# A change to a kernel

A Trainium2 kernel in raw Bass. Each change is traced through the code before it is run; then its result is given, and at the end why.

## The inputs

From the reference program:

~~~python
kernel_name = 'mk_flamingo_gated_d4_seqx_r4_9e7516'
~~~

The reference program's inputs, by name, type and shape:

~~~text
x: float32 [8, 112, 1024]
ctx_4096: float32 [8, 375, 1024]
g_xattn: float32 [4]
g_ffn: float32 [4]
L0_xattn_Wq: float32 [1536, 1024]
L0_xattn_Wk: float32 [384, 1024]
L0_xattn_Wv: float32 [384, 1024]
L0_xattn_Wo: float32 [1024, 1536]
L0_ffn_qweight: int8 [1024, 1024]
L0_ffn_wparams: float32 [1024]
L0_ffn_bias: float32 [1024]
L1_xattn_Wq: float32 [1024, 1024]
L1_xattn_bq: float32 [1024]
L1_xattn_Wk: float32 [1024, 1024]
L1_xattn_bk: float32 [1024]
L1_ffn_Wq: float32 [64, 1024]
L1_ffn_Wr: float32 [48, 64]
L1_ffn_aux_keys: float32 [256, 64]
L1_ffn_aux_values: float32 [256, 1024]
L1_ffn_Wvd: float32 [64, 1024]
L1_ffn_Wvu: float32 [1024, 64]
L1_ffn_Wu1: float32 [256, 1024]
L1_ffn_bu1: float32 [256]
L1_ffn_Wu2: float32 [1, 256]
L1_ffn_bu2: float32 [1]
L1_ffn_gate_w1: float32 []
L1_ffn_gate_bias: float32 []
L1_ffn_log_rel: float32 [256]
L2_xattn_Wq: float32 [1024, 1024]
L2_xattn_Wk: float32 [1024, 256]
L2_xattn_Wv: float32 [1024, 256]
L2_xattn_Wo: float32 [1024, 1024]
L2_ffn_w_gate_up: float32 [8192, 1024]
L2_ffn_w_down: float32 [1024, 4096]
L3_xattn_affine_w: float32 [16]
L3_xattn_affine_b: float32 [1]
L3_ffn_gate_w: float32 [8, 1024]
L3_ffn_lora_A: float32 [8, 64, 1024]
L3_ffn_lora_B: float32 [8, 1024, 64]
~~~

## The kernel

This version passes the check below. Parts that the changes do not touch are left out, as marked.

~~~python
from contextlib import ExitStack
import concourse.bass as bass
from concourse import mybir
F32 = mybir.dt.float32
BF16 = mybir.dt.bfloat16
FP8 = mybir.dt.float8e4
I8 = mybir.dt.int8
U32 = mybir.dt.uint32
ALU = mybir.AluOpType
ACT = mybir.ActivationFunctionType
AX = mybir.AxisListType.X
B, Q, D = 8, 112, 1024
CTX = 375
P = 128
KC = D // P
PAIRS = B // 2
# ... lines 17 to 21 left out
class Banks:
    def __init__(self, nc, ctx):
        self.tile = [ctx.enter_context(nc.psum_tensor(f"bank{k}", [P, 512], F32)) for k in range(8)]
        self.full = [ctx.enter_context(nc.semaphore(f"bank_full{k}")) for k in range(8)]
        self.free = [ctx.enter_context(nc.semaphore(f"bank_free{k}")) for k in range(8)]
        self.used = [0] * 8
class Turns:
    def __init__(self, banks, order, rounds):
        self.banks, self.at, self.per = banks, {}, [0] * 8
        for name, k in order:
            self.at[name] = (k, self.per[k])
            self.per[k] += 1
        self.start = list(banks.used)
        for k in range(8):
            banks.used[k] += rounds * self.per[k]
    def tile(self, name):
        return self.banks.tile[self.at[name][0]]
    def full(self, name):
        return self.banks.full[self.at[name][0]]
    def free(self, name):
        return self.banks.free[self.at[name][0]]
    def count(self, name, turn):
        k, n = self.at[name]
        return turn * self.per[k] + (self.start[k] + n + 1)
class Scope:
    def __init__(self, nc, ctx, stage):
        self.nc, self.ctx, self.stage = nc, ctx, stage
        self.sems = []
        ctx.callback(self.clear)
    def sb(self, name, shape, dt=F32):
        return self.ctx.enter_context(self.nc.sbuf_tensor(f"{self.stage}_{name}", shape, dt))
    def sem(self, name):
        self.sems.append(self.nc.alloc_semaphore(f"{self.stage}_{name}"))
        return self.sems[-1]
# ... lines 56 to 59 left out
class Consts:
    def __init__(self, nc, ctx):
        s = Scope(nc, ctx, "const")
        self.ident = s.sb("ident", [P, P])
        self.identb = s.sb("identb", [P, P], BF16)
        self.gates = s.sb("gates", [P, 8])
def rows(v, n):
    return v.rearrange("(a d) -> a d", a=1).broadcast_to([n, v.shape[0]])
def fold(w):
    return w.rearrange("(k p) n -> p k n", p=P)
def setup(nc, C, banks, g_xattn, g_ffn, masks):
    with ExitStack() as ctx:
# ... lines 72 to 88 left out
        def _(pe):
            for k in range(8):
                pe.sem_inc(banks.free[k], 1)
def stream_x(sp, x, x_in, x_out, x_loaded, x_done, x_stored):
    for s in range(2):
        sp.dma_start(x[:, s, :], x_in[s]).then_inc(x_loaded[s], 16)
    def store(b, p, s):
        sp.wait_ge(x_done, b + 1)
        sp.dma_start(x_out[b], x[:, s, :]).then_inc(x_stored[s], 16)
        sp.wait_ge(x_stored[s], p * 16 + 16)
    with sp.Fori(0, PAIRS - 1) as p:
        for s in range(2):
            store(p * 2 + s, p, s)
            sp.dma_start(x[:, s, :], x_in[p * 2 + (s + 2)]).then_inc(x_loaded[s], 16)
    for s in range(2):
        store(B - 2 + s, PAIRS - 1, s)
class Norm:
    def __init__(self, s, n):
        self.stats = s.sb("ln_stats", [Q, n, 2, 6])
        self.mv = s.sb("ln_mv", [Q, n, 2])
        self.std = s.sb("ln_std", [Q, n, 1])
        self.rstd = s.sb("ln_rstd", [Q, n, 1])
        self.var_ready = s.sem("var_ready")
        self.std_ready = s.sem("std_ready")
# ... lines 113 to 121 left out
        act.activation(self.std[:, i, :], self.std[:, i, :], ACT.Sqrt).then_inc(self.std_ready, 1)
    def scale(self, dve, x, z, i, b):
        dve.wait_ge(self.std_ready, b + 1)
# ... lines 125 to 130 stand in the diff
    dve.scalar_tensor_tensor(out=out, in0=rest, scalar=-(n + 1.0), in1=out, op0=ALU.mult, op1=ALU.add)
    dve.drain()
# ... lines 133 to 136 left out
def quantised_ffn(nc, C, banks, gate, x_in, x_out, qweightT, wparams, bias):
    QMAX = 127.0
    with ExitStack() as ctx:
        s_ = Scope(nc, ctx, "qffn")
# ... lines 141 to 143 left out
        bi = s_.sb("bias", [Q, D])
# ... lines 145 to 160 left out
        turns = Turns(banks, [(("T", s), s) for s in range(2)]
# ... lines 162 to 164 left out
        def _(sp):
            sp.dma_start(w8[:].bitcast(U32), fold(qweightT)).then_inc(w_loaded, 16)
            sp.dma_start(wp[:], rows(wparams, Q)).then_inc(rows_loaded, 16)
            sp.dma_start(bi[:], rows(bias, Q)).then_inc(rows_loaded, 16)
            stream_x(sp, x, x_in, x_out, x_loaded, x_done, x_stored)
        @block.vector
        def _(dve):
            dve.wait_ge(w_loaded, 16)
            dve.tensor_copy(w[:, 0:KC // 2, :], w8[:, 0:KC // 2, :]).then_inc(w_cast, 1)
            with dve.Fori(0, PAIRS) as p:
# ... lines 175 to 188 left out
                for s in range(2):
                    dve.drain()
                    dve.tensor_scalar(q[:, s, :], z[:, s, :], MAGIC, QMAX, ALU.subtract, ALU.min).then_inc(q_ready, 1)
# ... lines 192 to 233 left out
        def _(pool):
            pool.wait_ge(rows_loaded, 32)
            gp = C.gates[0:Q, gate:gate + 1]
# ... lines 237 to 246 left out
def turn_rows(pe, C, turns, src, name, s, p, n=2):
# ... lines 248 to 261 left out
def project(pe, turns, lhsT, w, name, s, p, n=2):
    for h in range(n):
        t = (name, s, h)
        pe.wait_ge(turns.free(t), turns.count(t, p))
        for k in range(w.shape[1]):
# ... lines 267 to 273 stand in the diff
        wq, wk = s_.sb("wq", [P, KC, D]), s_.sb("wk", [P, KC, D])
        bq, bk = s_.sb("bq", [Q, D]), s_.sb("bk", [P, KC])
        x, z = s_.sb("x", [Q, 2, D]), s_.sb("z", [Q, 2, D])
        zT, qT, tT = (s_.sb(n, [P, 2, KC, Q]) for n in ("zT", "qT", "tT"))
        q, t_ = s_.sb("q", [Q, 2, D]), z
        cT, cN = s_.sb("ctxT", [P, 2, KC, CTX]), s_.sb("ctx", [CT, 2, CTILES, D])
# ... lines 280 to 285 stand in the diff
        x_stored = [s_.sem(f"x_stored{i}") for i in range(2)]
        ctx_loaded = [s_.sem(f"ctx_loaded{i}") for i in range(2)]
# ... lines 288 to 296 left out
        turns = Turns(banks, order, PAIRS)
        block = ctx.enter_context(nc.Block())
        @block.sync
        def _(sp):
            sp.dma_start(wq[:], fold(A["L1_xattn_WqT"])).then_inc(wq_loaded, 16)
            sp.dma_start(wk[:], fold(A["L1_xattn_Wk"])).then_inc(wk_loaded, 16)
            stream_x(sp, x, x_in, x_out, x_loaded, x_done, x_stored)
        @block.gpsimd
        def _(pool):
            pool.dma_start(bq[:], rows(A["L1_xattn_bq"], Q)).then_inc(b_loaded, 16)
# ... lines 307 to 312 stand in the diff
        @block.tensor
        def _(pe):
# ... lines 315 to 317 left out
            with pe.Fori(0, PAIRS) as p:
# ... lines 319 to 333 left out
                for s in range(2):
                    t = ("S", s, 0)
                    pe.wait_ge(tT_ready, p * 2 + (s + 1))
                    pe.wait_ge(ctx_loaded[s], p * 32 + 32)
# ... lines 338 to 361 left out
        def _(act):
            with act.Fori(0, PAIRS) as p:
                for s in range(2):
# ... lines 365 to 372 stand in the diff
                    t = ("S", s, 0)
                    act.wait_ge(max_ready, p * 2 + (s + 1))
                    act.activation(pr[:, s, :], turns.tile(t)[0:Q, 0:CTX], ACT.Exp, bias=nmax[:, s, :], scale=SCALE,
# ... lines 376 to 385 stand in the diff
                    dve.wait_ge(x_loaded[s], p * 16 + 16)
                    norm.statistics(dve, x[:, s, :], s)
# ... lines 388 to 393 stand in the diff
                        dve.wait_ge(turns.full(t), turns.count(t, p))
# ... lines 395 to 400 stand in the diff
                        dve.tensor_copy(t_[:, s, h * 512:(h + 1) * 512], turns.tile(t)[0:Q, :]).then_inc(turns.free(t), 1)
                    dve.drain().then_inc(t_ready, 1)
                for s in range(2):
# ... lines 404 to 408 left out
                    dve.tensor_tensor(total[:, s, :], nmax[:, s, :], qbk[:, s, :], ALU.subtract)
                    dve.drain()
                    dve.tensor_scalar(nmax[:, s, :], total[:, s, :], qbk[:, s, :], SCALE, ALU.add, ALU.mult).then_inc(max_ready, 1)
                for s in range(2):
# ... lines 413 to 419 left out
                    dve.tensor_scalar(coef[:, s, :], coef[:, s, :], C.gates[0:Q, gate:gate + 1], None, ALU.mult)
# ... lines 421 to 430 left out
def memory_ffn(nc, C, banks, gate, x_in, x_out, A):
    BOT, RDIM, NSLOT, HU = 64, 48, 256, 256
    TAU_LOW, TAU_HIGH, EARLY_EXIT = 0.5, 2.0, 0.05
    with ExitStack() as ctx:
        s_ = Scope(nc, ctx, "mem")
# ... lines 436 to 463 left out
        prep = Turns(banks, [("lsum", 0), ("rk", 1), ("av", 2)], 1)
        turns = Turns(banks, [(("zT", s, h), 2 * s + h) for s in range(2) for h in range(2)]
# ... lines 466 to 475 left out
        def _(sp):
            with sp.Fori(0, PAIRS) as p:
                for s in range(2):
                    sp.wait_ge(pre_free[s], p + 1)
                    sp.dma_start(x[:, s, :], x_in[p * 2 + s]).then_inc(pre_loaded[s], 16)
            for s in range(2):
                sp.wait_ge(pre_free[s], PAIRS + 1)
            stream_x(sp, x, x_in, x_out, x_loaded, x_done, x_stored)
# ... lines 484 to 554 left out
        def _(act):
# ... lines 556 to 561 left out
            with act.Fori(0, PAIRS) as p:
                act.wait_ge(pre_var, p + 1)
                act.activation(log_var[:], var_z[:], ACT.Ln, bias=1.0).then_inc(pre_log, 1)
            with act.Fori(0, PAIRS) as p:
# ... lines 566 to 573 left out
                for c in range(2):
                    act.activation(hidT[:, c, :], turns.tile("hid")[:, c * 2 * Q:(c + 1) * 2 * Q], ACT.Gelu_apprx_tanh,
                                   bias=bu1[:, c:c + 1])
# ... lines 577 to 581 left out
                for s in range(2):
                    act.wait_ge(max_ready, p * 2 + (s + 1))
                    act.activation(w[:, s, :], attn[:, s, :], ACT.Exp, bias=nmax[:, s:s + 1], accum_out=rsum[:, s:s + 1])
                    act.drain().then_inc(w_ready, 1)
                act.activation(log_var[:], var_z[:], ACT.Ln, bias=1.0)
                act.wait_ge(turns.full("learned"), turns.count("learned", p))
                act.activation(learned[:], turns.tile("learned")[0:Q, 0:2], ACT.Sigmoid, bias=bu2[:]).then_inc(turns.free("learned"), 1)
                act.drain().then_inc(sig_ready, 1)
                act.wait_ge(un_ready, p + 1)
                act.activation(coef[:], unsure[:], ACT.Sigmoid, bias=gbias[:], scale=gw1[:]).then_inc(gate_ready, 1)
# ... lines 592 to 595 left out
        def _(dve):
            for s in range(2):
                dve.sem_inc(pre_free[s], 1)
# ... lines 599 to 617 left out
            dve.sem_inc(lsum_ready, 1)
            dve.wait_ge(prep.full("lsum"), prep.count("lsum", 0))
            dve.tensor_scalar(rmean[:], prep.tile("lsum")[0:Q, 0:1], 1.0 / (B * Q), 1e-6, ALU.mult, ALU.add)\
# ... lines 621 to 624 left out
            gc = C.gates[0:Q, gate:gate + 1]
            with dve.Fori(0, PAIRS) as p:
# ... lines 627 to 636 left out
                for s in range(2):
# ... lines 638 to 646 left out
                    dve.match_replace(left[:, s, :], best[:, s, :], route[:, s, :], -3e38)
# ... lines 648 to 667 left out
                dve.tensor_scalar(unsure[:], unsure[:], TAU_LOW, 1.0 / (TAU_HIGH - TAU_LOW), ALU.subtract, ALU.mult)
# ... lines 669 to 686 left out
def experts_ffn(nc, C, banks, gate, x_in, x_out, A):
    NE, RANK = 8, 64
    R = NE * RANK
    with ExitStack() as ctx:
        s_ = Scope(nc, ctx, "moe")
# ... lines 692 to 695 left out
        place, placef = s_.sb("place", [Q, 2, 8], U32), s_.sb("placef", [Q, 2, 8])
# ... lines 697 to 705 left out
        turns = Turns(banks, [(("zT", s, i), 4 * s + i) for s in range(2) for i in range(2)]
                      + [((n, s), 4 * s + i) for n, i in (("gate", 2), ("h", 3)) for s in range(2)]
# ... lines 708 to 712 left out
        def _(sp):
            stream_x(sp, x, x_in, x_out, x_loaded, x_done, x_stored)
# ... lines 715 to 721 left out
        def _(pe):
            pe.wait_ge(w_loaded, 16 * len(weights))
            with pe.Fori(0, PAIRS) as p:
# ... lines 725 to 727 left out
                for s in range(2):
                    pe.wait_ge(zT_ready, p * 2 + (s + 1))
                    for name, w, n in (("gate", gT, NE), ("h", aT, R)):
# ... lines 731 to 742 left out
        def _(act):
            with act.Fori(0, PAIRS) as p:
# ... lines 745 to 748 left out
                for s in range(2):
                    t = ("gate", s)
                    act.wait_ge(max_ready, p * 2 + (s + 1))
                    act.activation(prob[:, s, :], turns.tile(t)[0:Q, 0:NE], ACT.Exp, bias=nmax[:, s:s + 1]).then_inc(turns.free(t), 1)
# ... lines 753 to 756 left out
        def _(dve):
            dve.wait_ge(numbered, 1)
            gc = C.gates[0:Q, gate:gate + 1]
            with dve.Fori(0, PAIRS) as p:
# ... lines 761 to 765 left out
                for s in range(2):
                    t = ("gate", s)
                    dve.wait_ge(turns.full(t), turns.count(t, p))
                    dve.tensor_reduce(nmax[:, s:s + 1], turns.tile(t)[0:Q, 0:NE], AX, ALU.max, negate=True).then_inc(max_ready, 1)
                for s in range(2):
# ... lines 771 to 779 left out
                    dve.max_index(place[:, s, :], best[:, s, :], prob[:, s, :])
# ... lines 781 to 794 left out
                    dve.tensor_tensor(h[:, s, :].rearrange("q (e r) -> q e r", e=NE),
                                      turns.tile(t)[0:Q, :].rearrange("q (e r) -> q e r", e=NE),
                                      w8[:, s, :].unsqueeze(2).broadcast_to([Q, NE, RANK]), ALU.mult).then_inc(turns.free(t), 1)
# ... lines 798 to 805 left out
def latent_attention(nc, C, banks, gate, x_in, x_out, A, nearest):
# ... lines 807 to 813 left out
    with ExitStack() as ctx:
        s_ = Scope(nc, ctx, "latent")
# ... lines 816 to 820 left out
        q, qT = s_.sb("q", [Q, DQ]), s_.sb("qT", [HD, H, Q])
        pr, pT = s_.sb("probs", [Q, 2, S]), s_.sb("probsT", [P, 2, 4, Q])
# ... lines 823 to 838 stand in the diff
            s_.sem(n) for n in ("max_ready", "probs_ready", "pT_ready", "heads_done", "o_ready", "oT_ready", "y_ready", "x_done"))
        groups = ([("v", i) for i in range(CTILES)] + [("zT", 0, i) for i in range(2)] + [("v", 3)]
# ... lines 841 to 850 left out
        turns = Turns(banks, order, B)
        block = ctx.enter_context(nc.Block())
        @block.sync
        def _(sp):
            def load_x(b, s):
                sp.dma_start(x[:, s, :], x_in[b]).then_inc(x_loaded[s], 16)
# ... lines 857 to 866 stand in the diff
                    load_x(p * 2 + s, s)
# ... lines 868 to 879 stand in the diff
            pool.dma_start(wo[:], fold(A["L0_xattn_WoT"])).then_inc(wo_loaded, 16)
            with pool.Fori(0, PAIRS) as p:
# ... lines 882 to 885 left out
        def _(pe):
# ... lines 887 to 892 left out
            def sequence(b):
                pe.wait_ge(ctx_loaded, b * 16 + 16)
# ... lines 895 to 951 left out
                pe.wait_ge(wo_loaded, 16)
                for i in range(2):
# ... lines 954 to 995 stand in the diff
                              turns.tile(("qT", i))[0:HD, 0:4 * Q].rearrange("p (j q) -> p j q", j=4))
                        act.drain().then_inc(qT_ready, 1)
                    for h in range(H):
                        t = ("S", h)
                        act.wait_ge(max_ready, b * H + (h + 1))
                        if h >= 2:
                            act.wait_ge(turns.full(("pT", h - 2)), turns.count(("pT", h - 2), b))
# ... lines 1003 to 1011 stand in the diff
                    act.drain().then_inc(oT_ready, 1)
                    for i in range(2):
                        empty(("y", i), y[:, i * 512:(i + 1) * 512], turns.tile(("y", i))[0:Q, :],
                              scale=C.gates[0:Q, gate:gate + 1])
                    act.drain().then_inc(y_ready, 1)
                    act.wait_ge(x_done, b + 1)
                    act.dma_start(x_out[b], x[:, s, :]).then_inc(x_stored[s], 16)
# ... lines 1019 to 1050 stand in the diff
                            t = ("S", h)
                            dve.wait_ge(turns.full(t), turns.count(t, b))
                            dve.tensor_reduce(nmax[:, h:h + 1], turns.tile(t)[0:Q, 0:S], AX, ALU.max, negate=True)\
# ... lines 1054 to 1068 left out
                        if h >= 0 and h % G == G - 1:
# ... lines 1070 to 1074 left out
                            dve.tensor_tensor(o[:, g * G * HD:(g + 1) * G * HD].rearrange("q (h d) -> q h d", h=G),
                                              turns.tile(t)[0:Q, 0:G * HD].rearrange("q (h d) -> q h d", h=G),
                                              rsum[:, g * G:(g + 1) * G].unsqueeze(2).broadcast_to([Q, G, HD]), ALU.mult)\
                               .then_inc(turns.free(t), 1)
                            dve.drain().then_inc(o_ready, 1)
def grouped_attention(nc, C, banks, gate, x_in, x_out, A, wall, scales, codes):
# ... lines 1081 to 1083 left out
    with ExitStack() as ctx:
        s_ = Scope(nc, ctx, "grouped")
# ... lines 1086 to 1104 left out
        ctx_loaded = [s_.sem(f"ctx_loaded{i}") for i in range(2)]
# ... lines 1106 to 1125 left out
        turns = Turns(banks, order, B)
# ... lines 1127 to 1130 left out
        def every(eng, sequence):
            with eng.Fori(0, PAIRS - 1) as p:
# ... lines 1133 to 1137 left out
        def _(sp):
            sp.dma_start(wk[:], fold(A["L2_xattn_Wk"])).then_inc(wkv_loaded, 16)
            sp.dma_start(cT[:, 0], A["ctxT"][0].rearrange("(k p) n -> p k n", p=P)).then_inc(ctx_loaded[0], 16)
            sp.dma_start(wv[:], fold(A["L2_xattn_Wv"])).then_inc(wkv_loaded, 16)
            for s in range(2):
                sp.dma_start(x[:, s, :], x_in[s]).then_inc(x_loaded[s], 16)
            sp.dma_start(wq[:], fold(A["L2_xattn_Wq"])).then_inc(wq_loaded, 16)
            sp.dma_start(cT[:, 1], A["ctxT"][1].rearrange("(k p) n -> p k n", p=P)).then_inc(ctx_loaded[1], 16)
            sp.dma_start(wo[:], fold(A["L2_xattn_Wo"])).then_inc(wo_loaded, 16)
            def sequence(p, s, last):
                for n in range(3):
                    slot, turn, u = unit(p, s, n)
                    sp.wait_ge(code_ready, p * 6 + (3 * s + n + 1))
                    sp.dma_start(codes[u], code[:, slot, :].bitcast(U32)).then_inc(code_stored[slot], 16)
                    sp.dma_start(scales[u], scale[:, slot, :]).then_inc(code_stored[slot], 16)
                more = not isinstance(p, int)
                if more:
                    sp.wait_ge(ctx_free[s], p + 1)
                    sp.dma_start(cT[:, s], A["ctxT"][p * 2 + (s + 2)].rearrange("(k p) n -> p k n", p=P)).then_inc(ctx_loaded[s], 16)
                sp.wait_ge(x_done, p * 2 + (s + 1))
                sp.dma_start(x_out[p * 2 + s], x[:, s, :]).then_inc(x_stored[s], 16)
                sp.wait_ge(x_stored[s], p * 16 + 16)
                if more:
                    sp.dma_start(x[:, s, :], x_in[p * 2 + (s + 2)]).then_inc(x_loaded[s], 16)
# ... lines 1162 to 1165 left out
        def _(pe):
# ... lines 1167 to 1181 left out
            with pe.Fori(0, PAIRS) as p:
                for s in range(2):
                    b = p * 2 + s
                    pe.wait_ge(ctx_loaded[s], p * 16 + 16)
# ... lines 1186 to 1244 left out
        def _(act):
            for i in range(2):
                act.sem_inc(code_stored[i], 32)
            norm.root(act, 0, 0)
            def sequence(p, s, last):
                b = p * 2 + s
                def coded(n, first, last):
                    slot, turn, _ = unit(p, s, n)
                    if first == 0:
                        act.wait_ge(code_stored[slot], turn * 32 + 32)
                    for i in range(first, last):
                        t = ("w", n, i)
                        act.wait_ge(turns.full(t), turns.count(t, b))
                        act.sem_inc(passed, 1)
                        o = code[:, slot, :].rearrange("p (k i c) -> p k i c", i=4, c=P)[:, :, i, :] if n < 2 else \
                            code[:, slot, i * D:(i + 1) * D].rearrange("p (k c) -> p k c", c=P)
# ... lines 1261 to 1284 left out
                act.sem_inc(ctx_free[s], 1)
# ... lines 1286 to 1301 left out
                for m in range(QUADS + 2):
                    if m < QUADS:
                        for j in range(4):
# ... lines 1305 to 1309 left out
                            act.activation(pr[:, m % 3, j, :], turns.tile(t)[0:Q, 0:CTX], ACT.Exp, bias=nmax[:, m, j:j + 1],
# ... lines 1311 to 1321 left out
        def _(pool):
            for i in range(2):
                pool.dma_start(raw[:, i], wall[i]).then_inc(raw_loaded[i], 16)
            def sequence(p, s, last):
                b = p * 2 + s
                for n in range(3):
# ... lines 1328 to 1330 left out
                    slot, _, u = unit(p + after // 6, after // 3 % 2, after % 3)
                    pool.wait_ge(raw_free, p * 6 + (3 * s + n + 1))
                    pool.dma_start(raw[:, slot], wall[u]).then_inc(raw_loaded[slot], 16)
                for m in range(QUADS):
                    pool.wait_ge(sum_ready, b * QUADS + (m + 1))
                    pool.sem_inc(passed, 1)
# ... lines 1337 to 1341 left out
        def _(dve):
            def rounding(p, s, n):
                slot, turn, _ = unit(p, s, n)
                m = 4 if n < 2 else 1
                sc, rs = scale[:, slot, 0:m], rscale[:, slot, 0:m]
                dve.wait_ge(raw_loaded[slot], turn * 16 + 16)
                dve.wait_ge(code_stored[slot], turn * 32 + 32)
                dve.tensor_reduce(sc, raw[:, slot, :].rearrange("p (r w) -> p r w", r=m), AX, ALU.max, apply_absolute_value=True)
# ... lines 1350 to 1355 left out
                for i in range(4):
                    v = raw[:, slot, i * D:(i + 1) * D]
                    dve.tensor_scalar(v, v, rscale[:, slot, i % m:i % m + 1], MAGIC, ALU.mult, ALU.add)
                dve.drain()
                for i in range(4):
# ... lines 1361 to 1363 left out
                    op = dve.tensor_scalar(rounded[:, i % 2, :], raw[:, slot, i * D:(i + 1) * D], MAGIC, 7.0, ALU.subtract, ALU.min)
# ... lines 1365 to 1373 left out
            def sequence(p, s, last):
# ... lines 1375 to 1402 left out
                for i in range(2):
# ... lines 1404 to 1406 left out
                    dve.scalar_tensor_tensor(out=x[:, s, c], in0=turns.tile(t)[0:Q, :], scalar=C.gates[0:Q, gate:gate + 1],
# ... lines 1408 to 1410 left out
def hadamard_ffn(nc, C, banks, gate, x_in, x_out, A, scales, codes):
# ... lines 1412 to 1414 left out
    with ExitStack() as ctx:
        s_ = Scope(nc, ctx, "ffn")
# ... lines 1417 to 1450 left out
        def _(sp):
# ... lines 1452 to 1457 left out
            sp.dma_start(wd[:].bitcast(U32), codes[16:24].rearrange("u p w -> p u w")).then_inc(w_loaded, 16)
            stream_x(sp, x, x_in, x_out, x_loaded, x_done, x_stored)
        @block.tensor
        def _(pe):
# ... lines 1462 to 1469 left out
            with pe.Fori(0, PAIRS) as p:
# ... lines 1471 to 1484 left out
                for j in range(16):
                    for name, u0 in (("g", 0), ("u", 8)):
                        t = (name, j)
                        pe.wait_ge(turns.free(t), turns.count(t, p))
                        pe.sem_inc(passed, 1)
# ... lines 1490 to 1505 left out
                for s in range(2):
# ... lines 1507 to 1515 left out
                    for i in range(2):
                        t = ("y", s, i)
                        pe.wait_ge(turns.free(t), turns.count(t, p))
                        pe.sem_inc(passed, 1)
# ... lines 1520 to 1524 left out
        def _(act):
            for i in range(2):
                t = ("sd", i)
                act.wait_ge(prep.full(t), prep.count(t, 0))
                act.activation(sdb[:, i * 512:(i + 1) * 512], prep.tile(t)[0:Q, :], ACT.Copy,
                               scale=C.gates[0:Q, gate:gate + 1]).then_inc(prep.free(t), 1)
# ... lines 1531 to 1576 left out
        def _(dve):
            dve.wait_ge(w_loaded, 16 * 8)
            dve.wait_ge(sdb_ready, 1)
            def integers(dst, src, m, scale, rscale, unit):
# ... lines 1581 to 1592 left out
                return dve.tensor_scalar(dst, src, MAGIC, 7.0, ALU.subtract, ALU.min)
            with dve.Fori(0, PAIRS) as p:
# ... lines 1595 to 1603 left out
                both = sxb[:].unsqueeze(1).broadcast_to([P, 2, N2])
# ... lines 1605 to 1620 left out
                for s in range(2):
                    for i in range(8):
# ... lines 1623 to 1630 left out
                        dve.tensor_tensor(o[:, :, 1], a[:, :, 0], t1, ALU.subtract).then_inc(turns.free(t), 1)
                    dve.drain().then_inc(sum_ready, 1)
                    for k in range(1, 5):
                        src, dst = (ha, hb) if k % 2 else (hb, ha)
                        (a, b), (c, d) = half(src[:], k), half(dst[:], k)
                        if k > 1:
                            dve.drain()
                            dve.wait_ge(diff_ready, (p * 2 + s) * 4 + (k - 1))
                            dve.sem_inc(sum_ready, 1)
                        sa, sb, sc = (v[:].rearrange("q (m two c) -> q m two c", two=2, c=P << k) for v in (src, src, dst))
                        dve.tensor_tensor(sc[:, :, 0], sa[:, :, 0], sb[:, :, 1], ALU.add)
                        for l in range(1 << k):
                            dve.tensor_tensor(d[:, :, l, SPLIT:P], a[:, :, l, SPLIT:P], b[:, :, l, SPLIT:P], ALU.subtract)
# ... lines 1644 to 1659 left out
def gather_points(nc, C, banks, gate, x_in, x_out, A, nearest):
    K, R, AR = 16, Q // 16, KC * Q // 16
    U = 2 * K
    with ExitStack() as ctx:
        s_ = Scope(nc, ctx, "points")
# ... lines 1665 to 1667 left out
        bias, count, eights = s_.sb("bias", [P, 1]), s_.sb("count", [P, 1]), s_.sb("eights", [P, KC])
        idx = s_.sb("idx", [P, 2, KC, K], U32)
# ... lines 1670 to 1690 left out
        for u in range(U + 2):
# ... lines 1692 to 1697 left out
            if u >= 2 and (u - 2) % 4 == 3:
                steps.append(("turn", (u - 2) // 4))
# ... lines 1700 to 1712 left out
        turns = Turns(banks, order, PAIRS)
        block = ctx.enter_context(nc.Block())
        @block.sync
        def _(sp):
            sp.dma_start(wcol[:], A["L3_xattn_affine_w"]).then_inc(consts_loaded, 16)
            sp.dma_start(sel[:], A["row_mask"]).then_inc(consts_loaded, 16)
            sp.dma_start(bias[:], rows(A["L3_xattn_affine_b"], P)).then_inc(consts_loaded, 16)
            sp.dma_start(count[:], A["count"]).then_inc(consts_loaded, 16)
            sp.dma_start(eights[:], rows(A["eights"], P)).then_inc(consts_loaded, 16)
            for s in range(2):
                sp.dma_start(x[:, s, :], x_in[s]).then_inc(x_loaded[s], 16)
            def sequence(p, s):
# ... lines 1725 to 1731 left out
                sp.dma_start(x_out[b], x[:, s, :]).then_inc(x_stored[s], 16)
                sp.wait_ge(x_stored[s], p * 16 + 16)
            with sp.Fori(0, PAIRS - 1) as p:
                for s in range(2):
                    sequence(p, s)
                    sp.dma_start(x[:, s, :], x_in[p * 2 + (s + 2)]).then_inc(x_loaded[s], 16)
# ... lines 1738 to 1740 left out
        def _(pool):
            with pool.Fori(0, PAIRS) as p:
                for s in range(2):
                    pool.wait_ge(idx_used, p * 2 + (s + 1))
                    pool.dma_start(idx[:, s], nearest[p * 2 + s]).then_inc(idx_loaded[s], 16)
        @block.tensor
        def _(pe):
            pe.wait_ge(wsel_ready, 1)
            with pe.Fori(0, PAIRS) as p:
                for name, i in steps:
                    if name == "spread":
# ... lines 1752 to 1754 left out
                        for h in range(2):
                            t = (name, i, h)
                            pe.wait_ge(turns.free(t), turns.count(t, p))
                            for j in range(4):
                                mm = pe.matmul(turns.tile(t)[:, j * P:(j + 1) * P], lob[:, s, 4 * h + j, k:k + 1].broadcast_to([P, P]),
# ... lines 1760 to 1779 left out
                    elif name == "turn":
# ... lines 1781 to 1783 left out
                        pe.sem_inc(passed, 1)
# ... lines 1785 to 1797 left out
        def _(act):
            with act.Fori(0, PAIRS) as p:
                norm.root(act, 0, p * 2)
                for name, i in steps:
# ... lines 1802 to 1811 left out
                    elif name == "turn":
# ... lines 1813 to 1819 left out
        def _(dve):
            dve.sem_inc(idx_used, 2)
            dve.wait_ge(consts_loaded, 80)
            dve.tensor_scalar(wsel[:], sel[:], wcol[:], None, ALU.mult).then_inc(wsel_ready, 1)
            def indices(p, s):
                dve.wait_ge(idx_loaded[s], p * 16 + 16)
                dve.tensor_copy(point[:, s], idx[:, s]).then_inc(idx_used, 1)
                dve.drain()
                dve.tensor_scalar(hi[:, s], point[:, s], 63.5, 1.0 / P, ALU.subtract, ALU.mult)
                dve.drain()
                dve.tensor_scalar(hi[:, s], hi[:, s], MAGIC, MAGIC, ALU.add, ALU.subtract)
# ... lines 1831 to 1833 left out
                dve.tensor_tensor(mask[:, s].rearrange("p t k a -> p (t k) a"),
                                  hi[:, s].rearrange("p t k -> p (t k)").unsqueeze(2).broadcast_to([P, KC * K, KC]),
                                  eights[:].unsqueeze(1).broadcast_to([P, KC * K, KC]), ALU.is_equal)
            def points(p, s):
                norm.scale(dve, x[:, s, :], z[:, s, :], s, p * 2 + s).then_inc(z_ready, 1)
            def split(p, s):
                t = ("table", s)
                dve.wait_ge(turns.full(t), turns.count(t, p))
                dve.tensor_scalar(table[:, s], turns.tile(t)[:, 0:AR], bias[:], None, ALU.add).then_inc(turns.free(t), 1)
# ... lines 1843 to 1845 left out
                dve.tensor_tensor(rest[:, s], table[:, s], part[0][:, s], ALU.subtract)
# ... lines 1847 to 1849 left out
                dve.tensor_tensor(part[2][:, s], rest[:, s], part[1][:, s], ALU.subtract)
                dve.drain().then_inc(table_ready, 1)
            def keep(p, i):
                t, s, k = ("look", i), i // K, i % K
                dve.wait_ge(turns.full(t), turns.count(t, p))
                dve.tensor_tensor(kept[:, i % 2], turns.tile(t)[:, 0:KC * AR].rearrange("p (t a r) -> p t a r", t=KC, a=KC),
                                  mask[:, s, :, k, :].unsqueeze(3).broadcast_to([P, KC, KC, R]), ALU.mult).then_inc(turns.free(t), 1)
# ... lines 1857 to 1859 left out
            def update(p, s):
                for h in range(2):
# ... lines 1862 to 1864 left out
                    op = dve.scalar_tensor_tensor(out=xs, in0=turns.tile(t)[0:Q, :].rearrange("f (j q) -> f j q", j=4),
                                                  scalar=C.gates[0:Q, gate:gate + 1], in1=xs, op0=ALU.mult, op1=ALU.add)
                    op.then_inc(turns.free(t), 1)
                dve.drain().then_inc(x_done, 1)
            with dve.Fori(0, PAIRS) as p:
# ... lines 1870 to 1873 left out
                points(p, 0)
                split(p, 0)
                for i in range(U + 1):
# ... lines 1877 to 1879 left out
                    if i == 8:
                        points(p, 1)
# ... lines 1882 to 1898 left out
def layout(a):
# ... lines 1900 to 1910 left out
    out["planes"] = a["ctx_4096"][:, 0:2].reshape(B, 2 * D)
    out["points"] = a["ctx_4096"][:, 0:2].reshape(B, 2, KC, P).transpose(0, 3, 1, 2)
# ... lines 1913 to 1931 left out
def program(nc, A, x_in, x_out, only=None):
    with ExitStack() as ctx:
        banks = Banks(nc, ctx)
        C = Consts(nc, ctx)
        setup(nc, C, banks, A["g_xattn"], A["g_ffn"], A)
        def dram(name, shape, dt=F32):
            return nc.dram_tensor(name, shape, dt, kind="Internal").ap()
        stages = {
# ... lines 1940 to 1946 stand in the diff
            "knn": lambda i, o: gather_points(nc, C, banks, 3, i, o, A, idx),
            "moe": lambda i, o: experts_ffn(nc, C, banks, 7, i, o, A),
        }
        idx = dram("nearest", (B, P, KC, 16), U32)
        scales, codes = dram("scales", (24, P, 4)), dram("codes", (24, P, 1024), U32)
        if only:
            idx = A["nearest_in"] if only == "knn" else idx
            if only == "ffn":
                scales, codes = A["scales_in"], A["codes_in"]
            stages[only](x_in, x_out)
            return
        now = x_in
        for n, (name, stage) in enumerate(stages.items()):
            then = x_out if n == len(stages) - 1 else dram(f"x_after_{name}", (B, Q, D))
            stage(now, then)
            now = then
def kernel(**inputs):
# ... lines 1964 to 1968 left out
    A = {n: nc.dram_tensor(n, v.shape, mybir.dt.from_np(v.dtype), kind="ExternalInput").ap() for n, v in arrays.items()}
    out = nc.dram_tensor("x_final", (B, Q, D), F32, kind="ExternalOutput").ap()
    program(nc, A, A["x"], out)
    return run_bass_kernel_spmd(nc, [arrays], core_ids=[0]).results[0]["x_final"]
~~~

## The check

Each version is built for the chip and then run in the instruction-level simulator with its race detector on. The run must end, and the outputs must be finite and agree with the reference within bounds. A version can fail by a data race, a semaphore race, a deadlock, NaN or inf, wrong values, a read of memory that it has not written, or a refusal by the build. The simulator fills memory that was never written with NaN and refuses most reads of bytes that still belong to an earlier tile.

## Change 1, to the kernel above

~~~diff
--- before.py
+++ after.py
@@ -125,6 +125,65 @@
         dve.reciprocal(self.rstd[:, i, :], self.std[:, i, :])
         dve.drain()
         return dve.tensor_scalar(z, x, self.mv[:, i, 0:1], self.rstd[:, i, :], ALU.subtract, ALU.mult)
+class Nearest:
+    def __init__(self, s, tiles, slots, ranks, A):
+        self.tiles, self.slots, self.ranks, self.A = tiles, slots, ranks, A
+        n = len(tiles)
+        self.xy, self.here = s.sb("xy", [P, slots, 2, D]), s.sb("here", [P, slots, 2, KC])
+        self.near, self.far = s.sb("near", [P, slots, D]), s.sb("far", [P, slots, D])
+        self.top, self.rank = s.sb("top", [P, 2, 8]), s.sb("rank", [P, n, 2, 8], U32)
+        self.xy_loaded = [s.sem(f"xy_loaded{i}") for i in range(slots)]
+        self.xy_free, self.here_ready, self.sq_ready, self.sq_free, self.rank_ready, self.rank_stored = (
+            s.sem(n) for n in ("xy_free", "here_ready", "sq_ready", "sq_free", "rank_ready", "rank_stored"))
+    def credits(self, dve):
+        dve.sem_inc(self.xy_free, self.slots)
+        dve.sem_inc(self.sq_free, self.slots)
+        dve.sem_inc(self.rank_stored, 16)
+    def load(self, sp, b, slot):
+        sp.wait_ge(self.xy_free, b + 1)
+        sp.dma_start(self.xy[:, slot], self.A["planes"][b].rearrange("(a n) -> a n", a=1).broadcast_to([P, 2 * D])
+                     .rearrange("p (c n) -> p c n", c=2)).then_inc(self.xy_loaded[slot], 16)
+        sp.dma_start(self.here[:, slot], self.A["points"][b]).then_inc(self.xy_loaded[slot], 16)
+    def begin(self, dve, b, slot, turn):
+        dve.wait_ge(self.xy_loaded[slot], turn * 32 + 32)
+        dve.tensor_scalar(self.here[:, slot], self.here[:, slot], -1.0, None, ALU.mult).then_inc(self.here_ready, 1)
+    def squares(self, act, b, slot, i):
+        n, t = len(self.tiles), self.tiles[i]
+        k = (slot * n + i) % self.slots
+        if i == 0:
+            act.wait_ge(self.here_ready, b + 1)
+        act.wait_ge(self.sq_free, b * n + (i + 1))
+        act.activation(self.near[:, k], self.xy[:, slot, 0], ACT.Square, bias=self.here[:, slot, 0, t:t + 1])
+        act.activation(self.far[:, k], self.xy[:, slot, 1], ACT.Square, bias=self.here[:, slot, 1, t:t + 1])\
+           .then_inc(self.sq_ready, 1)
+    def sort(self, dve, b, slot, i):
+        n = len(self.tiles)
+        k = (slot * n + i) % self.slots
+        near, far, top = self.near[:, k], self.far[:, k], self.top
+        dve.wait_ge(self.sq_ready, b * n + (i + 1))
+        if i == 0:
+            dve.wait_ge(self.rank_stored, b * 16 + 16)
+        dve.scalar_tensor_tensor(out=near, in0=near, scalar=-1.0, in1=far, op0=ALU.mult, op1=ALU.subtract)
+        dve.drain()
+        dve.max(top[:, 0, :], near)
+        dve.drain()
+        dve.max_index(self.rank[:, i, 0, :], top[:, 0, :], near)
+        dve.match_replace(far, top[:, 0, :], near, -3e38)
+        dve.drain()
+        dve.max(top[:, 1, :], far)
+        dve.drain()
+        dve.max_index(self.rank[:, i, 1, :], top[:, 1, :], far)
+        dve.drain().then_inc(self.sq_free, 1)
+        if i == n - 1:
+            dve.sem_inc(self.xy_free, 1)
+            dve.sem_inc(self.rank_ready, 1)
+    def store(self, eng, b):
+        t0, n = self.tiles[0], len(self.tiles)
+        eng.wait_ge(self.rank_ready, b + 1)
+        eng.dma_start(self.ranks[b][:, t0:t0 + n, :].rearrange("p t k -> p (t k)"), self.rank[:].rearrange("p t a k -> p (t a k)"))\
+           .then_inc(self.rank_stored, 16)
+    def stored(self, eng):
+        eng.wait_ge(self.rank_stored, 16 * B + 16)
 def divide(dve, out, rest, n):
     dve.tensor_scalar(rest, out, 1.0 / n, None, ALU.mult)
     dve.drain()
@@ -267,7 +326,7 @@
             mm = pe.matmul(turns.tile(t)[0:Q, :], lhsT[:, k, :], w[:, k, h * 512:(h + 1) * 512],
                            start=(k == 0), stop=(k == w.shape[1] - 1))
         mm.then_inc(turns.full(t), 1)
-def plain_attention(nc, C, banks, gate, x_in, x_out, A):
+def plain_attention(nc, C, banks, gate, x_in, x_out, A, nearest):
     SCALE = float(D) ** -0.5
     with ExitStack() as ctx:
         s_ = Scope(nc, ctx, "plain")
@@ -280,6 +339,7 @@
         pr, pT = s_.sb("probs", [Q, 2, CTX]), s_.sb("probsT", [CT, 2, CTILES, Q])
         nmax, rsum, coef = (s_.sb(n, [Q, 2, 1]) for n in ("nmax", "rsum", "coef"))
         qbk, total = s_.sb("qbk", [Q, 2, 1]), s_.sb("total", [Q, 2, 1])
+        points = Nearest(s_, [4, 5, 6, 7], 2, nearest, A)
         norm = Norm(s_, 2)
         wq_loaded, wk_loaded, b_loaded = s_.sem("wq_loaded"), s_.sem("wk_loaded"), s_.sem("b_loaded")
         x_loaded = [s_.sem(f"x_loaded{i}") for i in range(2)]
@@ -307,6 +367,8 @@
             pool.dma_start(bk[:], A["L1_xattn_bk"]).then_inc(b_loaded, 16)
             with pool.Fori(0, PAIRS) as p:
                 for s in range(2):
+                    points.load(pool, p * 2 + s, s)
+                for s in range(2):
                     pool.wait_ge(ctx_free[s], p + 1)
                     pool.dma_start(cT[:, s], A["ctxT"][p * 2 + s].rearrange("(k p) n -> p k n", p=P)).then_inc(ctx_loaded[s], 16)
                     pool.dma_start(cN[:, s], A["ctx_4096"][p * 2 + s].rearrange("(t p) n -> p t n", p=CT)).then_inc(ctx_loaded[s], 16)
@@ -365,8 +427,13 @@
                     norm.root(act, s, p * 2 + s)
                 for s in range(2):
                     copy_turned(act, turns, zT[:, s], "zT", s, p, zT_ready)
+                for i in range(4):
+                    points.squares(act, p * 2, 0, i)
                 for s in range(2):
                     copy_turned(act, turns, qT[:, s], "qT", s, p, qT_ready)
+                points.store(act, p * 2)
+                for i in range(4):
+                    points.squares(act, p * 2 + 1, 1, i)
                 for s in range(2):
                     copy_turned(act, turns, tT[:, s], "tT", s, p, tT_ready)
                 for s in range(2):
@@ -376,10 +443,13 @@
                                    accum_out=rsum[:, s, :])
                     act.drain().then_inc(turns.free(t), 1)
                     act.drain().then_inc(probs_ready, 1)
+                points.store(act, p * 2 + 1)
+            points.stored(act)
         @block.vector
         def _(dve):
             for s in range(2):
                 dve.sem_inc(ctx_free[s], 1)
+            points.credits(dve)
             dve.wait_ge(b_loaded, 32)
             with dve.Fori(0, PAIRS) as p:
                 for s in range(2):
@@ -388,6 +458,10 @@
                 for s in range(2):
                     norm.scale(dve, x[:, s, :], z[:, s, :], s, p * 2 + s).then_inc(z_ready, 1)
                 for s in range(2):
+                    points.begin(dve, p * 2 + s, s, p)
+                for s in range(2):
+                    for i in range(2):
+                        points.sort(dve, p * 2, 0, 2 * s + i)
                     for h in range(2):
                         t = ("q", s, h)
                         c = slice(h * 512, (h + 1) * 512)
@@ -395,6 +469,8 @@
                         dve.tensor_tensor(q[:, s, c], turns.tile(t)[0:Q, :], bq[:, c], ALU.add).then_inc(turns.free(t), 1)
                     dve.drain().then_inc(q_ready, 1)
                 for s in range(2):
+                    for i in range(2):
+                        points.sort(dve, p * 2 + 1, 1, 2 * s + i)
                     for h in range(2):
                         t = ("t", s, h)
                         dve.wait_ge(turns.full(t), turns.count(t, p))
@@ -823,16 +899,12 @@
         o, oT = q, s_.sb("oT", [P, OC, Q])
         y = z
         nmax, rsum = s_.sb("nmax", [Q, H]), s_.sb("rsum", [Q, H])
-        xy, here = s_.sb("xy", [P, 2, D]), s_.sb("here", [P, 2, KC])
-        near, far = s_.sb("near", [P, D]), s_.sb("far", [P, D])
-        top, rank = s_.sb("top", [P, 2, 8]), s_.sb("rank", [P, KC, 2, 8], U32)
+        points = Nearest(s_, [0, 1, 2, 3], 1, nearest, A)
         norm = Norm(s_, 1)
         wk_loaded, wv_loaded, wq_loaded, wo_loaded = (s_.sem(n) for n in ("wk_loaded", "wv_loaded", "wq_loaded", "wo_loaded"))
         x_loaded = [s_.sem(f"x_loaded{i}") for i in range(2)]
         x_stored = [s_.sem(f"x_stored{i}") for i in range(2)]
-        hT_free, ctx_loaded, xy_free, xy_loaded = (s_.sem(n) for n in ("hT_free", "ctx_loaded", "xy_free", "xy_loaded"))
-        here_ready, sq_ready, sq_free, rank_ready, rank_stored = (
-            s_.sem(n) for n in ("here_ready", "sq_ready", "sq_free", "rank_ready", "rank_stored"))
+        hT_free, ctx_loaded = s_.sem("hT_free"), s_.sem("ctx_loaded")
         z_ready, zT_ready, v_ready, kT_ready, q_ready, qT_ready = (
             s_.sem(n) for n in ("z_ready", "zT_ready", "v_ready", "kT_ready", "q_ready", "qT_ready"))
         max_ready, probs_ready, pT_ready, heads_done, o_ready, oT_ready, y_ready, x_done = (
@@ -857,10 +929,7 @@
             def load_rest(b):
                 sp.wait_ge(hT_free, b + 1)
                 sp.dma_start(hT[:, :, 0:CTX], A["ctxT"][b].rearrange("(k p) n -> p k n", p=P)).then_inc(ctx_loaded, 16)
-                sp.wait_ge(xy_free, b + 1)
-                sp.dma_start(xy[:], A["planes"][b].rearrange("(a n) -> a n", a=1).broadcast_to([P, 2 * D])
-                             .rearrange("p (c n) -> p c n", c=2)).then_inc(xy_loaded, 16)
-                sp.dma_start(here[:], A["points"][b]).then_inc(xy_loaded, 16)
+                points.load(sp, b, 0)
             with sp.Fori(0, PAIRS) as p:
                 for s in range(2):
                     sp.wait_ge(x_stored[s], p * 16 + 16)
@@ -868,12 +937,11 @@
                     load_rest(p * 2 + s)
             for s in range(2):
                 sp.wait_ge(x_stored[s], 16 * PAIRS + 16)
-            sp.wait_ge(rank_stored, 16 * B + 16)
+            points.stored(sp)
         @block.gpsimd
         def _(pool):
             for s in range(2):
                 pool.sem_inc(x_stored[s], 16)
-            pool.sem_inc(rank_stored, 16)
             pool.dma_start(wv[:], fold(A["L0_xattn_WvT"])).then_inc(wv_loaded, 16)
             pool.dma_start(wk[:], fold(A["L0_xattn_WkT"])).then_inc(wk_loaded, 16)
             pool.dma_start(wq[:], fold(A["L0_xattn_WqT"])).then_inc(wq_loaded, 16)
@@ -954,42 +1022,30 @@
                     fill(("y", i), b, lambda k: oT[:, k, :], lambda k: wo[:, k, i * 512:(i + 1) * 512], Q, 512, OC)
             with pe.Fori(0, B) as b:
                 sequence(b)
-        def squares(act, t):
-            act.activation(near[:], xy[:, 0, :], ACT.Square, bias=here[:, 0, t:t + 1])
-            act.activation(far[:], xy[:, 1, :], ACT.Square, bias=here[:, 1, t:t + 1]).then_inc(sq_ready, 1)
         @block.scalar
         def _(act):
             with act.Fori(0, PAIRS) as p:
                 for s in range(2):
                     b = p * 2 + s
-                    tile = 0
-                    def distances():
-                        nonlocal tile
-                        if tile == 0:
-                            act.wait_ge(here_ready, b + 1)
-                        act.wait_ge(sq_free, b * KC + (tile + 1))
-                        squares(act, tile)
-                        tile += 1
                     def empty(t, dst, src, scale=1.0):
                         act.wait_ge(turns.full(t), turns.count(t, b))
                         act.activation(dst, src, ACT.Copy, scale=scale).then_inc(turns.free(t), 1)
                     norm.root(act, 0, b)
                     for i in range(CTILES):
                         empty(("v", i), v[0:CT, i, :], turns.tile(("v", i))[0:CT, 0:DK])
-                        if i < 2:
-                            distances()
+                        if i == 1:
+                            points.squares(act, b, 0, 0)
                     copy_turned(act, turns, hT[:, :, CTX:S], "zT", 0, b, zT_ready)
                     empty(("v", 3), v[0:Q, 3, :], turns.tile(("v", 3))[0:Q, 0:DK])
                     act.drain().then_inc(v_ready, 1)
                     for i in range(KV):
                         empty(("k", i), kT[:, i, :], turns.tile(("k", i))[0:HD, 0:S])
-                        distances()
+                        if i < 3:
+                            points.squares(act, b, 0, i + 1)
                     act.drain().then_inc(kT_ready, 1)
                     for i in range(3):
                         empty(("q", i), q[:, i * 512:(i + 1) * 512], turns.tile(("q", i))[0:Q, :], scale=SCALE)
                         act.drain().then_inc(q_ready, 1)
-                        if i < 2:
-                            distances()
                     act.sem_inc(hT_free, 1)
                     for i in range(4):
                         empty(("qT", i), qT[:, 4 * i:4 * i + 4, :],
@@ -1003,9 +1059,7 @@
                         act.activation(pr[:, h % 2, :], turns.tile(t)[0:Q, 0:S], ACT.Exp, bias=nmax[:, h:h + 1],
                                        accum_out=rsum[:, h:h + 1]).then_inc(turns.free(t), 1)
                         act.drain().then_inc(probs_ready, 1)
-                    act.wait_ge(rank_ready, b + 1)
-                    act.dma_start(nearest[b].rearrange("p t k -> p (t k)"), rank[:].rearrange("p t a k -> p (t a k)"))\
-                       .then_inc(rank_stored, 16)
+                    points.store(act, b)
                     for i in range(3):
                         empty(("oT", i), oT[:, 4 * i:4 * i + 4, :],
                               turns.tile(("oT", i))[:, 0:4 * Q].rearrange("p (j q) -> p j q", j=4))
@@ -1019,32 +1073,16 @@
         @block.vector
         def _(dve):
             dve.sem_inc(hT_free, 1)
-            dve.sem_inc(xy_free, 1)
-            dve.sem_inc(sq_free, 1)
+            points.credits(dve)
             with dve.Fori(0, PAIRS) as p:
                 for s in range(2):
                     b = p * 2 + s
                     dve.wait_ge(x_loaded[s], p * 16 + 16)
                     norm.statistics(dve, x[:, s, :], 0)
                     norm.scale(dve, x[:, s, :], z[:], 0, b).then_inc(z_ready, 1)
-                    dve.wait_ge(xy_loaded, b * 32 + 32)
-                    dve.tensor_scalar(here[:], here[:], -1.0, None, ALU.mult).then_inc(here_ready, 1)
-                    dve.wait_ge(rank_stored, b * 16 + 16)
-                    for t in range(KC):
-                        dve.wait_ge(sq_ready, b * KC + (t + 1))
-                        dve.scalar_tensor_tensor(out=near[:], in0=near[:], scalar=-1.0, in1=far[:], op0=ALU.mult, op1=ALU.subtract)
-                        dve.drain()
-                        dve.max(top[:, 0, :], near[:])
-                        dve.drain()
-                        dve.max_index(rank[:, t, 0, :], top[:, 0, :], near[:])
-                        dve.match_replace(far[:], top[:, 0, :], near[:], -3e38)
-                        dve.drain()
-                        dve.max(top[:, 1, :], far[:])
-                        dve.drain()
-                        dve.max_index(rank[:, t, 1, :], top[:, 1, :], far[:])
-                        dve.drain().then_inc(sq_free, 1)
-                    dve.sem_inc(xy_free, 1)
-                    dve.sem_inc(rank_ready, 1)
+                    points.begin(dve, b, 0, b)
+                    for i in range(4):
+                        points.sort(dve, b, 0, i)
                     for step in range(H + 3):
                         h = step
                         if h < H:
@@ -1940,7 +1978,7 @@
             "a0": lambda i, o: latent_attention(nc, C, banks, 0, i, o, A, idx),
             "qffn": lambda i, o: quantised_ffn(nc, C, banks, 4, i, o, A["L0_ffn_qweightT"], A["L0_ffn_wparams"],
                                                A["L0_ffn_bias"]),
-            "a1": lambda i, o: plain_attention(nc, C, banks, 1, i, o, A),
+            "a1": lambda i, o: plain_attention(nc, C, banks, 1, i, o, A, idx),
             "mem": lambda i, o: memory_ffn(nc, C, banks, 5, i, o, A),
             "a2": lambda i, o: grouped_attention(nc, C, banks, 2, i, o, A, A["L2_weights"], scales, codes),
             "ffn": lambda i, o: hadamard_ffn(nc, C, banks, 6, i, o, A, scales, codes),
~~~

### Trace

1. Hunks in order.
- New class `Nearest`: SBUF `xy`, `here`, `near`, `far`, `top`, `rank`; semaphores `xy_loaded[slot]`, `xy_free`, `here_ready`, `sq_ready`, `sq_free`, `rank_ready`, `rank_stored`; methods for load, negate, square, sort and store.
- `plain_attention` takes `nearest` and builds `Nearest(s_, [4, 5, 6, 7], 2, ...)`.
- Plain, pool: two `points.load` before the context loads.
- Plain, scalar: squares after the zT copies, store and squares after the qT copies, store at the end of each trip, `stored` after the loop.
- Plain, vector: credits, two `begin`, four sorts among the q blocks, four among the t blocks.
- Latent: its own buffers, semaphores and eight-tile loop become `Nearest(s_, [0, 1, 2, 3], 1, ...)`; the scalar squares move to v1, k0, k1, k2; the rank credit moves from pool to vector.
- `program`: `idx` goes to "a1".

2. Space in the plain stage, bytes per partition, with CT=125 and CTILES=3 read from CTX=375 (their definitions are left out). wq and wk 65536; bq 4096; bk 32; x and z 16384; zT, qT, tT 3·7168=21504; q 8192; cT 24000; cN 24576; pr 3000; pT 2688; small columns and norm about 170. That is about 170180. New: xy 16384, here 128, near 8192, far 8192, top 64, rank 256, giving 33216. With constants of 800 the sum is about 204200. The Trainium skill's SBUF page leaves about 208 KiB, 212992 bytes, so roughly 8.5 KiB remain. In latent every replaced buffer keeps its size except `rank`, which halves.

3. Can a load overwrite live `xy`? `sp.wait_ge(self.xy_free, b + 1)` with two credits in plain: b=0 needs 1, b=1 needs 2, both credits. b=2 into slot 0 needs 3, reached by the `sem_inc(self.xy_free, 1)` of b=0's fourth sort. b=7 into slot 1 needs 8, reached after b=5. A sort waits `sq_ready`, set by the second ACTIVATE on the scalar queue, so both reads of that tile are behind it. Latent has one credit: b=1 needs 2, after b=0. The slot is always free when reloaded.

4. Can `begin` see half a load? It waits `turn * 32 + 32`, and each turn gives two DMAs of 16. In plain the semaphore is per slot and turn=p: 32, 64, 96, 128. In latent turn=b: 32 up to 256. The next turn's DMAs cannot start before `xy_free`, so no early engine increments can fill the count; the DMA page's warning about shared semaphores does not apply, because the full total of the only outstanding pair is awaited.

5. `near`/`far` rotation. Plain: k=(slot·4+i)%2=i%2; with g=b·4+i, the square waits `sq_free >= g+1` against two credits. g=0 and 1 pass; g=2 needs one sort, of g=0, the same buffer; g=4 needs three sorts, 0 to 2; g=31 needs 30 sorts, 0 to 29. Each sort's increment is on a drain after the last `max_index`. Latent has k=0, one credit, so g needs all g earlier sorts. `sq_ready >= g+1` matches the scalar order: b=2p tiles 0–3, then 2p+1 tiles 0–3, the same as the sorts.

6. Negated `here`: `begin` increments `here_ready` by 1 in b order. Squares for b=2p wait 2p+1, for 2p+1 wait 2p+2. Both `begin` calls precede the sorts, so the values arrive without needing any square.

7. Single `rank` buffer under two sequences per trip: does b=1 overwrite ranks still being stored? Sort i=0 waits `rank_stored >= b*16+16`: b=0 needs the credit of 16; b=1 needs 32, that is, store 0 landed; b=7 needs 128. Store b waits `rank_ready >= b+1`, set after the fourth sort's drain. The vector credit precedes every sort and hence every store, so no wait has two possible fillers. The final wait is 16·8+16=144, eight stores and the credit.

8. Deadlock in plain, one trip. Vector: statistics, scale (z_ready), begin. Scalar: root, both zT copies, squares 0 and 1 of b=2p. Vector sorts 0, 1, then q of s=0; scalar squares 2, 3 follow as sorts free the buffers and stand ahead of the qT copies. Vector sorts 2, 3, then q of s=1. The qT copies then get both q_ready counts. `points.store(act, p * 2)` finds `rank_ready` already raised before q of s=1. Squares 0 and 1 of 2p+1 follow; vector sort 0 waits for the store, issued just before. Vector t of s=0 needs qT, copied already; sorts 2, 3 need squares 2, 3, which stand ahead of the tT copies and need only sorts 0 and 1. tT copies then get both t_ready counts. The last store finds the rank ready. Part of the tensor stream is left out, but it is not altered, and each scalar insertion depends only on vector work placed before the block its next copy needs.

9. Pool in plain: at p=1, load b=2 needs sorts of b=0, load b=3 needs sorts of b=1. Could these hold up context loads which those sorts need? The trip-0 context loads are issued before, and sorts use none of them. At p=3 the picture is the same, so no circle.

10. Latent order: squares 0 after v1, 1–3 after k0–k2: four in all, matching four sorts. `begin` follows scale, so z_ready does not wait on a square. Square 1 waits sort 0, which needs only square 0. The removed `rank_stored` wait reappears inside `sort` before the first write to `rank`.

11. Operand shapes: bias `here[:, slot, 0, t:t+1]` is [128,1], t up to 7 of 8. The store writes `ranks[b][:, 4:8, :]`, 64 contiguous words, from rank's 4·2·8=64. DRAM tiles 0–3 come from a0 and 4–7 from a1; both precede "knn" in `stages`, and `stored` holds each block's end until the writes land. No tile lacks a writer. The pool DMA neither transposes nor casts, and the scalar queue may issue a plain store.

12. Same-engine hazards: `top` and `near` have drains between write and read; `max_index` and `match_replace` only read `near` and `top`. The two `sem_inc` follow a drain; whether a bare `sem_inc` waits for that drain is not printed, but the removed block carried the identical sequence, and the PSUM page describes a drain as waiting for full idle.

13. Weighing: no fault met. The riskiest access is the lone `rank` buffer rewritten by b=2p+1 within the trip; `dve.wait_ge(self.rank_stored, b * 16 + 16)` closes it, with the store placed before the second squares so that no deadlock follows. The forecast is a pass, with residual doubt in unseen builder limits.

Verdict before the run: it passes the check (chance of passing: 88 in 100).

### Result

The version passed the check.

## Why change 1 passed

A near version deadlocked:

~~~text
DeadlockException: Deadlock detected!
simulate(): machine quiescent with 8 timeline(s) still parked — deadlock:
  Core 0: DVE waits for ACT, ACT waits for DVE.
  The program has branches, so an instruction said to be still to come may never run.
  Core 0: DVE is stuck at I-2772 (TensorScalarPtr, kernel.py:166): plain_rank_stored (Sem123) is 16 and must be >= 32. ACT I-2614 (DMACopy, kernel.py:183) would add 16, but comes 21 instructions after I-2578, where ACT is stuck; 1 more instruction would add to it.
[cut]
~~~

From that version to this one:

~~~diff
--- before.py
+++ after.py
@@ -432,4 +432,5 @@
                 for s in range(2):
                     copy_turned(act, turns, qT[:, s], "qT", s, p, qT_ready)
+                points.store(act, p * 2)
                 for i in range(4):
                     points.squares(act, p * 2 + 1, 1, i)
@@ -443,6 +444,5 @@
                     act.drain().then_inc(turns.free(t), 1)
                     act.drain().then_inc(probs_ready, 1)
-                for s in range(2):
-                    points.store(act, p * 2 + s)
+                points.store(act, p * 2 + 1)
             points.stored(act)
         @block.vector
~~~

One `rank` buffer serves both sequences of a trip in the plain stage. The first sort of 2p+1 runs `dve.wait_ge(self.rank_stored, b * 16 + 16)`, so at b=1 it needs 32: the credit of 16 plus the first store. `points.store(act, p * 2)`, placed ahead of `points.squares(act, p * 2 + 1, 1, i)`, supplies that 16. Its own wait, `rank_ready` at 1, is met by the fourth sort of b=0, which needs from ACT only work queued ahead of the store: the roots, behind scale, the zT copies, behind q of s=0, and the squares of b=0.

The near version issues both stores after the Exp loop. Its message shows `plain_rank_stored` at 16, the credit alone, needed 32, and the ACT DMACopy I-2614 lying 21 instructions beyond I-2578, where ACT is stuck. The printed part of the message says only that ACT waits for DVE; likely the wait is that of square 2 of b=1. That square needs `sq_free` at 7, two credits plus five sorts, and the fifth sort is the one DVE is stuck on. ACT's queue is in order, so the store cannot overtake.

The deciding rule comes from the code's counts and the message: a store that a sort waits for must stand ahead of the ACT work needing that sort.

The trace in hindsight. The forecast was right. Step 8 decided it, with step 7: the store is "issued just before" the wait of sort 0, and squares 2 and 3 come after it. The space sum and the counts 30 sorts, 128 and 144 recount correctly.

Step 10 is false in "which needs only square 0": sort 0 also waits `rank_stored` at b*16+16, met at b=0 by the credit and afterwards by the previous sequence's store, which stands earlier on ACT. Step 6's "without needing any square" holds only within a trip: from p=1 the loads that `begin` awaits need `xy_free` from the earlier trip's sorts, and so that trip's squares.

Steps 2 and 8 rested partly on left-out lines (CT, CTILES, the tensor stream). Step 12 leaned on the removed block for the bare `sem_inc` after a drain. The run settles space and the absence of deadlock; for that `sem_inc` it settles the simulator only, and the chip is not run.

To carry over. When two sequences share one result buffer inside a software-interleaved trip, check that the first store stands, on its in-order queue, ahead of every instruction that needs the second sequence's first write to that buffer.
